# A change to a kernel

A Trainium2 kernel in raw Bass. Each change is traced through the code before it is run; then its result is given, and at the end why.

## The inputs

From the reference program:

~~~python
kernel_name = 'mk_adaln_d2_jaxref_r4_621a87'
~~~

The reference program's inputs, by name, type and shape:

~~~text
L0_attn_x: float32 [4, 1024, 256]
L0_attn_W_in: float32 [256, 1024]
L0_attn_conv_w: float32 [512, 4]
L0_attn_conv_b: float32 [512]
L0_attn_W_x: float32 [512, 33]
L0_attn_dt_w: float32 [512]
L0_attn_dt_b: float32 [512]
L0_attn_A_log: float32 [512, 16]
L0_attn_D: float32 [512]
L0_attn_W_out: float32 [512, 256]
L0_ffn_Wr: float32 [256, 8]
L0_ffn_W1: float32 [8, 256, 384]
L0_ffn_W2: float32 [8, 384, 256]
L0_ffn_W3: float32 [8, 256, 384]
L0_c: float32 [4, 256]
L0_wmod: float32 [256, 1536]
L1_attn_Wqkv: float32 [3072, 256]
L1_attn_Wo: float32 [256, 1024]
L1_ffn_gate_w: float32 [16, 256]
L1_ffn_w1: float32 [16, 256, 512]
L1_ffn_w2: float32 [16, 512, 256]
L1_c: float32 [4, 256]
L1_wmod: float32 [256, 1536]
~~~

## The kernel

This version passes the check below. Parts that the changes do not touch are left out, as marked.

~~~python
from contextlib import ExitStack
import numpy as np
import concourse.bass as bass
from concourse import mybir
ALU = mybir.AluOpType
ACT = mybir.ActivationFunctionType
F32 = mybir.dt.float32
U32, I32 = mybir.dt.uint32, mybir.dt.int32
AX_X = mybir.AxisListType.X
P = 128
B, T, E = 4, 1024, 256
TILES = B * T // P
TPB = T // P
KE = E // P
EPS_LN = 1e-5
DI, NS, DC = 512, 16, 4
MD = DI // P
CH = 512
CPB = T // CH
CT = CH // P
# ... lines 21 to 27 left out
TILES0 = SLOTS0 // P
META = 4
# ... lines 30 to 55 left out
    def link(ins):
        count[0] += 1
        ins.then_inc(sem, 1)
        eng.wait_ge(sem, count[0])
# ... lines 60 to 93 left out
def phase_mamba(nc, d, sh):
    with ExitStack() as ctx:
        sb = lambda name, shape: ctx.enter_context(nc.sbuf_tensor(name, shape, F32))
        ps = lambda name, shape: ctx.enter_context(nc.psum_tensor(name, shape, F32))
        sem = ctx.enter_context(Semaphores(nc, "ss_"))
        CHUNKS, HALVES, GH = B * CPB, MD // 2, NS // 2
        HS, GS = 2 * NS, 4
        GC = HALVES * GH
        OWN = (1, 5)
        PE_GROUPS = (0, 2, 3, 1, 4, 6, 5, 7)
        OTHER = tuple(g for g in range(GH) if g not in OWN)
        NO, NV = len(OWN), len(OTHER)
# ... lines 106 to 261 left out
        def _(pe):
# ... lines 263 to 319 left out
            def turn(c, j):
                n = c * CT + j
                if j == 0:
                    for k in range(KE):
                        bank_free(c, f"turn{k}")
                pe.wait_ge(S["xn_ready"], n + 1)
                for k in range(KE):
                    mm = nc.tensor.transpose(proj_ps[k][:, j * P:(j + 1) * P], xn[:, n % CT, k * P:(k + 1) * P], sh.ident[:])
                mm.then_inc(S["xn_turned"], 1)
# ... lines 329 to 348 left out
            def turn_back(c, m):
                bank_free(c, f"back{m}")
                pe.wait_ge(S["y_taken"], c * MD + m + 1)
                bank = proj_ps[m % 2]
                for j in range(CT):
                    mm = nc.tensor.transpose(bank[:, j * P:(j + 1) * P], u[:, c % 2, m, j * P:(j + 1) * P], sh.ident[:])
                mm.then_inc(S["y_turned"], 1)
# ... lines 356 to 371 left out
            def sum_states(c, k):
                hf, g, i = k // HS, PE_GROUPS[k % HS // GS], k % GS
                par = i % 2
                first, last = k % HS < 2, k % HS >= HS - 2
# ... lines 376 to 452 left out
        def _(act):
# ... lines 454 to 457 left out
            def norm(c, j):
# ... lines 459 to 462 left out
                nc.scalar.activation(xn[:, n % CT, :], sh.x[:, n, :], ACT.Identity, bias=off[:, n:n + 1],
                                     scale=sh.rstd[:, n:n + 1]).then_inc(S["xn_ready"], 1)
            def take_turned(c, k):
# ... lines 466 to 471 left out
                nc.scalar.activation(h_in[:, c % 2, k, :], proj_ps[k][:], ACT.Identity, bias=mod_t[:, 0, k, 0, b:b + 1],
                                     scale=mod_t[:, 0, k, 1, b:b + 1]).then_inc(S["h_set"], 1)
            def take_main(c, m):
# ... lines 475 to 489 left out
                nc.scalar.activation(proj_ps[m % 2][:], proj_ps[m % 2][:], ACT.Identity, bias=sh.vecs[:, 0, m:m + 1],
                                     scale=sh.conv_w[:, m, DC - 1:DC]).then_inc(S["main_copied"], 1)
# ... lines 492 to 512 left out
            def silu_z(c):
                act.wait_ge(S["z_copied"], (c + 1) * MD)
                both = gate[:].rearrange("p (h m) t -> p h m t", m=2)[:, 0:2 + c % 2:1 + c % 2]
# ... lines 516 to 522 left out
            def take_raw(c, m):
                if m == 0:
                    act.wait_ge(S["delta_done"], c + 1)
                for dst, fun in ((delta, ACT.Relu), (u, ACT.Abs)):
                    ins = nc.scalar.activation(dst[:, c % 2, m, :], proj_ps[1][:], fun, bias=sh.vecs[:, 2, m:m + 1],
                                               scale=sh.vecs[:, 1, m:m + 1])
# ... lines 529 to 535 left out
            def decay(c, s):
# ... lines 537 to 557 left out
                nc.scalar.activation(da_ps[s % RING_DA][:], delta[:, c % 2, m, :], ACT.Exp,
                                     scale=sh.a_neg[:, m, n:n + 1]).then_inc(S["da_ready"], 1)
            def keep_own(c, hf, g):
                first = hf * HS + g * GS
                act.wait_ge(S["scanned"], scans_to(c, first + GS - 1))
                nc.scalar.copy(state[:, first:first + GS], own_h[:].rearrange("p n m t -> p (n m) t")[:, :, CH - 1]).then_inc(S["own_kept"], 1)
            def take_y(c, m):
# ... lines 565 to 568 left out
                nc.scalar.copy(u[:, c % 2, m, :], y_ps[par][:]).then_inc(S["y_taken"], 1)
            def take_out(c, pair):
                tile = c * CT + 2 * pair
                act.wait_ge(S["out_done"], c * 2 + pair + 1)
                nc.scalar.copy(sh.x[:, tile:tile + 2, :], proj_ps[pair][:].rearrange("p (i e) -> p i e", i=2)).then_inc(S["out_added"], 1)
# ... lines 574 to 654 left out
        def _(pool):
            def product(c, hf, g):
                at = groups_to(c, hf, g) - 1
                if c == 0 and g == 0:
                    pool.wait_ge(S["u_ready"], hf + 1)
                elif hf == 0 and g == 0:
                    pool.wait_ge(S["u_ready"], c + 2)
                if at == 1:
                    pool.wait_ge(S["mod_done"], 2)
                pool.wait_ge(b_loaded[at % RING_B], 16 * (at // RING_B + 1))
                if at >= RING_DBX:
                    pool.wait_ge(S["scanned"], (at - RING_DBX + 1) * GS)
                pair = u[:, c % 2, 2 * hf:2 * hf + 2, :].rearrange("p (o m) t -> p o m t", o=1).broadcast_to([P, 2, 2, CH])
                rows = b_all[:, at % RING_B].rearrange("p n (o t) -> p n o t", o=1).broadcast_to([P, 2, 2, CH])
                nc.gpsimd.tensor_tensor(dbx[:, at % RING_DBX], pair, rows, ALU.mult).then_inc(S["dbx_ready"], 1)
            def own_output(c, hf, g):
                at = groups_to(c, hf, g) - 1
                pool.wait_ge(S["scanned"], (at + 1) * GS)
                if c % CPB == 0:
                    pool.wait_ge(S["own_kept"], (c // CPB * HALVES + hf) * NO + OWN.index(g) + 1)
# ... lines 675 to 695 left out
            nc.gpsimd.memset(sh.ident[:], 0.0).then_inc(S["ident_set"], 1)
# ... lines 697 to 703 left out
            for m in range(MD):
                for j in range(DC - 1):
                    nc.gpsimd.tensor_scalar(taps[:, m, j, :], sh.ident[:], sh.conv_w[:, m, j:j + 1], None, ALU.mult).then_inc(S["taps_set"], 1)
# ... lines 707 to 724 left out
        def _(dve):
            def convolve(m, j):
                xm, w, bank = x_main[:, m % 2, j:j + CH], sh.conv_w[:, m, j:j + 1], proj_ps[m % 2][:]
# ... lines 728 to 741 left out
            def variance(n):
# ... lines 743 to 749 left out
                nc.vector.scalar_tensor_tensor(out=var, in0=var, scalar=1.0 / E, in1=dif, op0=ALU.mult, op1=ALU.add).then_inc(S["var_ready"], 1)
            def finish_norm(n):
                at = slice(*NORM_PARTS[n])
                mean, var, rstd = sh.mean[:, at], sh.var[:, at], sh.rstd[:, at]
                dve.wait_ge(S["std_ready"], n + 1)
# ... lines 755 to 760 left out
            def finish_mod(l):
# ... lines 762 to 767 left out
                link_mod(nc.vector.tensor_scalar(s, gates, 0.0, 2.0, ALU.is_ge, ALU.mult))
# ... lines 769 to 775 left out
            def scan(c, s):
# ... lines 777 to 780 left out
                if c % CPB == 1:
                    if is_own(s):
                        if i == 0:
                            dve.wait_ge(S["own_kept"], (c // CPB * HALVES + hf) * NO + OWN.index(g) + 1)
                    else:
                        dve.wait_ge(S["states_kept"], hc_at(c // CPB, s) + 1)
                h = da_ps[s % RING_DA][:]
                out = h
                if is_own(s):
                    before = (c * HALVES + hf) * NO + OWN.index(g) - 1
                    if before < 0 and i == 0:
                        dve.wait_ge(S["mod_stored"], 16)
                    elif before >= 0:
                        dve.wait_ge(S["own_summed"], before * GS + i + 1)
                    out = own_h[:, i // 2, par, :]
                nc.vector.tensor_tensor_scan(out, h, dbx[:, at % RING_DBX, i // 2, par, :], 0.0 if c % CPB == 0 else state[:, s:s + 1],
# ... lines 797 to 818 left out
            for m in range(MD):
                nc.vector.tensor_scalar(d_diag[:, m, :], sh.ident[:], sh.vecs[:, 3, m:m + 1], None, ALU.mult).then_inc(S["diag_set"], 1)
# ... lines 821 to 851 left out
def phase_route(nc, d, sh):
    NE = EXPERTS0
    RT = 4
    with ExitStack() as ctx:
        sb = lambda name, shape, dt=F32: ctx.enter_context(nc.sbuf_tensor(f"rt_{name}", shape, dt))
        ps = lambda name, shape: ctx.enter_context(nc.psum_tensor(f"rt_{name}", shape, F32))
        sem = ctx.enter_context(Semaphores(nc, "rt_"))
        gate_w = sb("gate_w", [P, KE, NE])
        half = sb("half", [P, 4, E])
        row8 = sb("row8", [P, TPB, E])
        meta, token, spare = sb("meta", [P, TILES, META]), sb("token", [P, TILES]), sb("spare", [P, 1])
        lane, block_at = sb("lane", [P, P]), sb("block_at", [P, TILES0])
        hot_lane, hot_block = sb("hot_lane", [P, 2, 2, TPB, P]), sb("hot_block", [P, 2, 2, TPB, TILES0])
# ... lines 865 to 871 stand in the diff
        rank = sb("rank", [P, TILES, NE])
        mask = sb("mask", [P, 2, TILES, NE])
        both = sb("both", [P, TILES, NE])
        iota_e = sb("iota_e", [P, TILES, NE])
        top = sb("top", [P, 2, TILES])
        idx = sb("idx", [P, TILES])
        tri = sb("tri", [P, P])
        ones = sb("ones", [P, P])
        run_on = sb("run_on", [P, NE, TILES])
        total = sb("total", [P, NE, TILES])
        before = sb("before", [P, NE, TILES])
        count = sb("count", [P, NE])
        count_i = sb("count_i", [P, NE], I32)
        padded = sb("padded", [P, NE])
        ends = sb("ends", [P, NE])
        offs = sb("offs", [P, NE])
        slot = sb("slot", [P, 2, TILES])
        wsum = sb("wsum", [P, TILES])
        tiles_at = sb("tiles_at", [P, TILES0])
# ... lines 891 to 905 stand in the diff
        def _(sp):
            sp.dma_start(gate_w[:], d["L0_ffn_Wr"].rearrange("(k p) n -> p k n", p=P)).then_inc(gate_in, 16)
            with sp.Fori(0, B) as b:
                for th in range(CPB):
                    sp.wait_ge(row_ready, b * TPB + (th + 1) * CT + 4)
                    rows = d["rows0"][bass.ds(b * T + th * CH, CH), 0:E].rearrange("(j p) e -> p j e", p=P)
                    sp.dma_start(rows, row8[:, th * CT:(th + 1) * CT, :]).then_inc(rows_copied[th], 16)
            for e in range(EXPERTS0):
                for i, name in enumerate(("L0_ffn_W1", "L0_ffn_W3")):
                    sp.dma_start(sh.w13[:, e, i], d[name][e].rearrange("(k p) f -> p k f", p=P)).then_inc(sh.e0_w_in, 16)
                sp.dma_start(sh.w2_0[:, e], d["L0_ffn_W2"][e].rearrange("(m p) f -> p m f", p=P)).then_inc(sh.e0_w_in, 16)
            sp.wait_ge(meta_ready, 1)
            with nc.allow_non_contiguous_dma(reason="four numbers a row"):
                sp.dma_start(d["rows0"][:, E:].rearrange("(t p) c -> p t c", p=P), meta[:]).then_inc(meta_stored, 16)
            for th in range(CPB):
                sp.wait_ge(rows_copied[th], 16 * B + 1)
            sp.wait_ge(meta_stored, 16)
        @block.gpsimd
        def _(pool):
            nc.gpsimd.memset(tri[:], 1.0).then_inc(pool_chain, 1)
            nc.gpsimd.memset(ones[:], 1.0).then_inc(pool_chain, 1)
            pool.wait_ge(pool_chain, 2)
            nc.gpsimd.affine_select(out=tri[:], in_=tri[:], compare_op=ALU.is_gt, fill=0.0, base=0, pattern=[[1, P]],
                                    channel_multiplier=-1).then_inc(consts_ready, 1)
            nc.gpsimd.iota(iota_e[:], pattern=[[0, TILES], [1, NE]], base=0, channel_multiplier=0,
                           allow_small_or_imprecise_dtypes=True).then_inc(consts_ready, 1)
            nc.gpsimd.memset(run_on[:], 1.0).then_inc(pool_chain, 1)
            pool.wait_ge(pool_chain, 3)
            nc.gpsimd.memset(run_on[:, :, 0:1], 0.0).then_inc(consts_ready, 1)
            nc.gpsimd.iota(tiles_at[:], pattern=[[P, TILES0]], base=0, channel_multiplier=0,
                           allow_small_or_imprecise_dtypes=True).then_inc(consts_ready, 1)
            for dst, pattern, base, step in ((token, [[P, TILES]], 1, 1), (spare, [[0, 1]], B * T + 1, 1), (lane, [[1, P]], 0, 0),
# ... lines 938 to 1008 stand in the diff
            finish_stats(nc, dve, link, sh, var_ready, std_ready)
            dve.wait_ge(sh.route_mods_in, 16)
            def row_free(b, j):
                dve.wait_ge(row_turned, b * TPB + j + 1)
                if j % CT == 0:
                    dve.wait_ge(rows_copied[j // CT], b * 16 + 1)
            norm_rows(nc, dve, sh, half, row8, half_ready, row_ready, row_free)
            over = lambda a: a.rearrange("p (t o) -> p t o", o=1).broadcast_to([P, TILES, NE])
            dve.wait_ge(score_ready, 1)
            dve.wait_ge(consts_ready, 8)
            values = logits
            for k in range(2):
                link(nc.vector.tensor_reduce(top[:, k], values[:], AX_X, ALU.max))
                link(nc.vector.tensor_tensor(cand[:], values[:], over(top[:, k]), ALU.is_lt))
                link(nc.vector.scalar_tensor_tensor(out=cand[:], in0=cand[:], scalar=float(NE), in1=iota_e[:], op0=ALU.mult, op1=ALU.add))
                chosen = meta[:, :, 3] if k == 0 else idx[:]
                link(nc.vector.tensor_reduce(chosen, cand[:], AX_X, ALU.min))
                link(nc.vector.tensor_tensor(mask[:, k], iota_e[:], over(chosen), ALU.is_equal))
                if k == 0:
                    link(nc.vector.scalar_tensor_tensor(out=scores[:], in0=mask[:, 0], scalar=-3e38, in1=values[:], op0=ALU.mult, op1=ALU.add))
                    values = scores
            nc.vector.tensor_tensor(both[:], mask[:, 0], mask[:, 1], ALU.add).then_inc(masks_ready, 1)
            nc.vector.tensor_tensor(sh.weight[:, 1], top[:, 1], top[:, 0], ALU.subtract).then_inc(gap_ready, 1)
            link(nc.vector.tensor_copy(meta[:, :, 0], token[:]))
            dve.wait_ge(exp_ready, 1)
            link(nc.vector.tensor_scalar(wsum[:], sh.weight[:, 1], 1.0, None, ALU.add))
            link(nc.vector.reciprocal(sh.weight[:, 0], wsum[:]))
# ... lines 1036 to 1057 stand in the diff
                link(nc.vector.tensor_reduce(slot[:, k], scores[:], AX_X, ALU.add))
            link(nc.vector.tensor_copy(slot_i[:], slot[:]))
            link(nc.vector.tensor_scalar(slot_i[:], slot_i[:], 7, None, ALU.arith_shift_right))
            link(nc.vector.tensor_copy(block_of[:], slot_i[:]))
            link(nc.vector.scalar_tensor_tensor(out=lane_of[:], in0=block_of[:], scalar=float(-P), in1=slot[:], op0=ALU.mult, op1=ALU.add))
            wide = lambda a, b, n: a[:, :, b * TPB:(b + 1) * TPB].rearrange("p k (t o) -> p k t o", o=1).broadcast_to([P, 2, TPB, n])
            every = lambda a, n: a[:].rearrange("p (k t o) -> p k t o", k=1, t=1).broadcast_to([P, 2, TPB, n])
            for b in range(B):
                if b >= 2:
# ... lines 1067 to 1075 stand in the diff
            for b in range(1, B):
                link(nc.vector.tensor_scalar(sh.later[:, b - 1], held[:], float(b * T), None, ALU.is_gt))
def phase_experts0(nc, d, sh):
    U = 4
    with ExitStack() as ctx:
        sb = lambda name, shape: ctx.enter_context(nc.sbuf_tensor(f"e0_{name}", shape, F32))
        ps = lambda name, shape: ctx.enter_context(nc.psum_tensor(f"e0_{name}", shape, F32))
        sem = ctx.enter_context(Semaphores(nc, "e0_"))
        w13, w2 = sh.w13, sh.w2_0
        xs = sb("xs", [P, U, ROW])
        xt = sb("xt", [P, 2, KE, P])
        w_now = sb("w_now", [P, 2, 2, KE, H0])
        act_h = sb("act_h", [P, 2, MH0, P])
        prod = sb("prod", [P, 2, MH0, P])
        ys, gate_row, weight = sb("ys", [P, U, E]), sb("gate_row", [P, U, E]), sb("weight", [P, U])
        x_ps = ps("x_ps", [P, KE, P])
        h_ps = [ps(f"h_ps{i}", [P, MH0, P]) for i in range(2)]
        g_ps = [ps(f"g_ps{i}", [P, MH0, P]) for i in range(2)]
        y_ps = [ps(f"y_ps{i}", [P, E]) for i in range(2)]
        x_in = [sem(f"x_in{i}") for i in range(U)]
        x_turned, x_copied, w_copied, h_done, silu_done, prod_done, y_done, y_copied, steps_set, weight_chain, gate_chain = (
            sem(n) for n in "x_turned x_copied w_copied h_done silu_done prod_done y_done y_copied steps_set weight_chain gate_chain".split())
        added = [sem(f"added{i}") for i in range(2)]
        block = ctx.enter_context(nc.Block())
        LOOPS = TILES0 // U
        assert TILES0 % U == 0
        def tiles(eng, body, apart=1):
            for j in range(apart * U):
                body(j, j % U, j // U)
            with eng.Fori(apart, LOOPS - 1) as q:
                for r in range(U):
                    body(q * U + r, r, q)
            for r in range(U):
                body(TILES0 - U + r, r, LOOPS - 1)
        exists = lambda j: not isinstance(j, int) or 0 <= j < TILES0
# ... lines 1111 to 1116 stand in the diff
            def gather(j):
                if j >= U:
                    pool.wait_ge(x_turned, j - U + 1)
                    pool.wait_ge(weight_chain, 2 * (j - U + 1))
                nc.gpsimd.indirect_dma_start(out=xs[:, j % U, :], out_offset=None, in_=d["rows0"],
                                             in_offset=bass.IndirectOffsetOnAxis(ap=sh.gather_i[:, j:j + 1], axis=0)).then_inc(x_in[j % U], 16)
            def add(j):
                pool.wait_ge(y_copied, j + 1)
                if j >= 2:
                    pool.wait_ge(added[j % 2], j // 2 * 16)
                nc.gpsimd.indirect_dma_start(out=d[("sums0", "more0")[j % 2]], out_offset=bass.IndirectOffsetOnAxis(ap=sh.add_i[:, j:j + 1], axis=0),
                                             in_=ys[:, j % U, :], in_offset=None, compute_op=ALU.add).then_inc(added[j % 2], 16)
# ... lines 1129 to 1131 left out
            pool.wait_ge(sh.x_stored, 16 * B * CPB)
            for j in range(TILES0 + BEHIND):
                if j + AHEAD < TILES0:
# ... lines 1135 to 1137 left out
            for i in range(2):
                pool.wait_ge(added[i], TILES0 // 2 * 16)
        @block.tensor
        def _(pe):
            def turn_x(j, r, q):
# ... lines 1143 to 1145 left out
                for k in range(KE):
                    last = nc.tensor.transpose(x_ps[:, k, :], xs[:, r, k * P:(k + 1) * P], sh.ident[:])
                last.then_inc(x_turned, 1)
            def hidden(j, r):
# ... lines 1150 to 1153 left out
                for i, out_ps in ((0, h_ps), (1, g_ps)):
                    for m in range(MH0):
                        for k in range(KE):
                            last = nc.tensor.matmul(out_ps[r % 2][:, m, :], w_now[:, r % 2, i, k, m * P:(m + 1) * P], xt[:, r % 2, k, :],
                                                    start=(k == 0), stop=(k == KE - 1))
                last.then_inc(h_done, 1)
            def output(j, r):
                e = nc.tensor.value_load(sh.owner_i[0:1, bass.ds(j, 1)], min_val=0, max_val=EXPERTS0 - 1)
# ... lines 1162 to 1164 left out
                for m in range(MH0):
                    last = nc.tensor.matmul(y_ps[r % 2][:], prod[:, r % 2, m, :], w2[:, e, m, :], start=(m == 0), stop=(m == MH0 - 1))
                last.then_inc(y_done, 1)
            def body(j, r, q):
                if exists(j + 1):
                    turn_x(j + 1, (r + 1) % U, q + (r + 1) // U)
                hidden(j, r)
                if exists(j - 1):
                    output(j - 1, (r - 1) % U)
# ... lines 1174 to 1176 left out
            output(TILES0 - 1, U - 1)
        @block.scalar
        def _(act):
            def copy_x(j, r):
                act.wait_ge(x_turned, j + 1)
                if not early(j, 2):
                    act.wait_ge(h_done, j - 1)
                nc.scalar.copy(xt[:, r % 2], x_ps[:]).then_inc(x_copied, 1)
            def copy_w(j, r):
                e = nc.scalar.value_load(sh.owner_i[0:1, bass.ds(j, 1)], min_val=0, max_val=EXPERTS0 - 1)
                if not early(j, 2):
                    act.wait_ge(h_done, j - 1)
                nc.scalar.copy(w_now[:, r % 2], w13[:, e]).then_inc(w_copied, 1)
# ... lines 1190 to 1194 left out
            def body(j, r, q):
                if exists(j + 1):
                    copy_w(j + 1, (r + 1) % U)
                    copy_x(j + 1, (r + 1) % U)
# ... lines 1199 to 1204 left out
        def _(dve):
# ... lines 1206 to 1210 left out
            def read_weight(j, r, q):
                dve.wait_ge(x_in[r], q * 16 + 16)
                if not early(j, U):
                    dve.wait_ge(y_copied, j - U + 1)
                at = weight[:, r:r + 1]
                nc.vector.scalar_tensor_tensor(out=at, in0=xs[:, r, E + 3:E + 4], scalar=sh.owner[:, bass.ds(j, 1)], in1=xs[:, r, E + 1:E + 2],
# ... lines 1217 to 1219 left out
            def gate_rows(j, r):
                for b in range(1, B):
                    before = sh.mods[:, 2, 0, :] if b == 1 else gate_row[:, r, :]
                    if b > 1:
                        dve.wait_ge(gate_chain, j * (B - 1) + b - 1)
                    nc.vector.scalar_tensor_tensor(out=gate_row[:, r, :], in0=sh.mods[:, 1, b, :], scalar=sh.later[:, b - 1, bass.ds(j, 1)], in1=before,
                                                   op0=ALU.mult, op1=ALU.add).then_inc(gate_chain, 1)
            def scale_y(j, r, q):
# ... lines 1228 to 1230 left out
                if not early(j, U):
                    dve.wait_ge(added[r % 2], (q * (U // 2) - U // 2 + r // 2 + 1) * 16)
                nc.vector.scalar_tensor_tensor(out=ys[:, r], in0=y_ps[r % 2][:], scalar=weight[:, r:r + 1], in1=gate_row[:, r, :],
                                               op0=ALU.mult, op1=ALU.mult).then_inc(y_copied, 1)
            def body(j, r, q):
# ... lines 1236 to 1238 left out
                if exists(j - 1):
                    scale_y(j - 1, (r - 1) % U, q - (1 if r < 1 else 0))
# ... lines 1241 to 1245 left out
def phase_experts1(nc, d, sh):
    S1 = CAP1 // P
    HALF = CAP1 // 2
    with ExitStack() as ctx:
        sb = lambda name, shape: ctx.enter_context(nc.sbuf_tensor(f"e1_{name}", shape, F32))
        ps = lambda name, shape: ctx.enter_context(nc.psum_tensor(f"e1_{name}", shape, F32))
        sem = ctx.enter_context(Semaphores(nc, "e1_"))
# ... lines 1253 to 1266 left out
        w1_in, w2_in, x_in = ([sem(f"{n}{i}") for i in range(2)] for n in ("w1_in", "w2_in", "x_in"))
        mods_in, consts_ready, steps_set, meta_chain, gate_chain, rows_set, added = (
            sem(n) for n in "mods_in consts_ready steps_set meta_chain gate_chain rows_set added".split())
        x_turned, x_copied, h_done, h_act, y_done, y_copied = (sem(n) for n in "x_turned x_copied h_done h_act y_done y_copied".split())
# ... lines 1271 to 1283 left out
        def _(sp):
            sp.dma_start(sh.mods[:, 2], d["mod_rows"][1, 5].partition_broadcast(P)).then_inc(mods_in, 16)
            def load(e, r, q):
                if not early(e, 2):
                    sp.wait_ge(x_turned, (e - 1) * S1)
                    sp.wait_ge(rows_set, e - 1)
                sp.dma_start(xs[:, r], d["slots1"][bass.ds(e * CAP1, CAP1), :].rearrange("(t p) f -> p t f", p=P)).then_inc(x_in[r], 16)
# ... lines 1291 to 1302 left out
        def _(pool):
            nc.gpsimd.iota(expert[:], pattern=[[1, EXPERTS1]], base=0, channel_multiplier=0,
                           allow_small_or_imprecise_dtypes=True).then_inc(consts_ready, 1)
            nc.gpsimd.iota(spare[:], pattern=[[P, S1]], base=B * T + 1, channel_multiplier=1,
                           allow_small_or_imprecise_dtypes=True).then_inc(consts_ready, 1)
# ... lines 1308 to 1316 left out
        def _(pe):
            def turn_x(e, r, q, t):
# ... lines 1319 to 1322 left out
                for k in range(KE):
                    last = nc.tensor.transpose(x_ps[(r + t) % 2][:, k, :], xs[:, r, t, k * P:(k + 1) * P], sh.ident[:])
                last.then_inc(x_turned, 1)
            def hidden(e, r, q):
                pe.wait_ge(x_copied, (e + 1) * S1)
                pe.wait_ge(w1_in[r], q * 16 + 16)
                for n in range(NH):
# ... lines 1330 to 1332 left out
                    for k in range(KE):
                        last = nc.tensor.matmul(h_ps[n % 4][:], w1[:, r, k, m * P:(m + 1) * P],
                                                xt[:, k, part * HALF:(part + 1) * HALF], start=(k == 0), stop=(k == KE - 1))
                    last.then_inc(h_done, 1)
            def output(e, r, q, t):
# ... lines 1338 to 1342 left out
                for m in range(MF1):
                    last = nc.tensor.matmul(y_ps[(r + t) % 2][:], hid[:, m, t * P:(t + 1) * P], w2[:, r, m, :],
                                            start=(m == 0), stop=(m == MF1 - 1))
                last.then_inc(y_done, 1)
# ... lines 1347 to 1366 left out
        def _(dve):
            def copy_x(e, r, t):
                dve.wait_ge(x_turned, e * S1 + t + 1)
# ... lines 1370 to 1389 left out
            def gate_rows(e, r, b):
                before = sh.mods[:, 2, 0, :]
                for t in range(S1):
                    if b > 1:
                        dve.wait_ge(gate_chain, e * (S1 * (B - 1)) + (b - 2) * S1 + t + 1)
                        before = gate_row[:, t, :]
# ... lines 1396 to 1416 left out
            dve.wait_ge(consts_ready, 2)
# ... lines 1418 to 1422 left out
def phase_attention(nc, d, sh):
# ... lines 1424 to 1427 left out
    PAIRS, NE = TPB // 2, EXPERTS1
    PIECES = 3 * CPB
    EARLY_OUT = 2
    with ExitStack() as ctx:
        sb = lambda name, shape: ctx.enter_context(nc.sbuf_tensor(f"at_{name}", shape, F32))
        ps = lambda name, shape: ctx.enter_context(nc.psum_tensor(f"at_{name}", shape, F32))
        sem = ctx.enter_context(Semaphores(nc, "at_"))
# ... lines 1435 to 1454 left out
        token = sb("token", [P, TILES])
        gate_w = sb("gate_w", [P, KE, NE])
        tri, ones = sb("tri", [P, P]), sb("ones", [P, P])
        chances, cand, rank, both, iota_e, scores = (sb(n, [P, TPB, NE]) for n in "chances cand rank both iota_e scores".split())
        mask = sb("mask", [P, 2, TPB, NE])
        run_on, plus, before = (sb(n, [P, NE, TPB]) for n in "run_on plus before".split())
# ... lines 1461 to 1549 left out
        def bank(n):
# ... lines 1551 to 1554 left out
        def _(pe):
            for name in ("qk_done", "qk_ready", "out_added", "pv_done", "attn_ready", "copied0", "copied1", "h_copied"):
                pe.sem_inc(S[name], 1)
            pe.sem_inc(S["row_turned"], 4)
            pe.wait_ge(sh.att_w_in, 16)
            pe.wait_ge(S["w_o_in"], 16)
            def turn_rows(nb, j):
# ... lines 1562 to 1565 left out
                for k in range(KE):
                    last = nc.tensor.transpose(qk_ps[:, k * P:(k + 1) * P], rows[:, j % 4, k * P:(k + 1) * P], sh.ident[:])
                last.then_inc(S["row_turned"], 1)
            def turn_pair(rb, pair):
                pe.wait_ge(S["r_row_ready"], rb * TPB + 2 * pair + 2)
                for j in range(2):
                    for k in range(KE):
                        last = nc.tensor.transpose(qk_ps[:, (j * KE + k) * P:(j * KE + k + 1) * P], r_rows[:, 2 * pair + j, k * P:(k + 1) * P],
                                                   sh.ident[:])
                last.then_inc(S["r_turned_done"], 1)
            def logits(rb, pair):
                pe.wait_ge(S["r_turn_copied"], rb * PAIRS + pair + 1)
                for j in range(2):
                    for k in range(KE):
                        last = nc.tensor.matmul(qk_ps[:, j * NE:(j + 1) * NE], r_turned[:, j, k, :], gate_w[:, k, :],
# ... lines 1581 to 1585 left out
                nc.tensor.matmul(qk_ps[:, TPB * NE:2 * TPB * NE], ones[:], both[:], start=True, stop=True).then_inc(S["ranked"], 1)
# ... lines 1587 to 1591 left out
            def batch(b, first_batch, last_batch):
                def project(h, i):
# ... lines 1594 to 1598 left out
                    if i < 4:
                        for k in range(KE):
                            last = nc.tensor.matmul(out, w_qkv[:, k, h, i // 2, :], h_b[:, i % 2, k, :], start=(k == 0), stop=(k == KE - 1))
                    else:
                        for t in range(CT):
                            at = slice(t * P, (t + 1) * P)
                            for k in range(KE):
                                last = nc.tensor.matmul(out[:, at], h_b[:, i % 2, k, at], w_qkv[:, k, h, 2, :], start=(k == 0), stop=(k == KE - 1))
# ... lines 1607 to 1618 left out
                def turn(n):
                    i = n % TPB
                    pe.wait_ge(S["normed"], b * N + n + 1)
                    for half in range(i // CT + 1):
                        pe.wait_ge(S[f"copied{half}"], (b * N + n + 1) if half == 0 else (b * (N // 2) + n // TPB * CT + i - CT + 1))
                        for j in range(half * CT, min(i + 1, (half + 1) * CT)):
                            last = nc.tensor.transpose(pt_ps[half][:, j % CT, :], probs[:, n % 3, j * P:(j + 1) * P], sh.ident[:])
                        last.then_inc(S[f"turned{half}"], 1)
# ... lines 1627 to 1730 left out
                def copy_turned(n):
                    i = n % TPB
                    for half in range(i // CT + 1):
                        m = min(i + 1, (half + 1) * CT) - half * CT
                        act.wait_ge(S[f"turned{half}"], (b * N + n + 1) if half == 0 else (b * (N // 2) + n // TPB * CT + i - CT + 1))
                        if n >= TPB and i % CT == 0 and half == 0:
                            act.wait_ge(S["pv_done"], b * (2 * HEADS) + n // CT)
                        at = slice(i % CT * P, (i % CT + 1) * P)
                        nc.scalar.copy(pt[i // CT][:, half * CT:half * CT + m, at], pt_ps[half][:, 0:m, :]).then_inc(S[f"copied{half}"], 1)
# ... lines 1740 to 1777 left out
                def link(ins):
                    count[0] += 1
                    ins.then_inc(S[f"stats{which}_chain"], 1)
                    dve.wait_ge(S[f"stats{which}_chain"], nb * STATS_OPS + count[0])
# ... lines 1782 to 1827 left out
                    v.tensor_tensor(both[:], mask[:, 0], mask[:, 1], ALU.add).then_inc(S["masks_ready"], 1)
# ... lines 1829 to 1868 left out
                dve.wait_ge(S["row_turned"], tile + 1)
                nc.vector.scalar_tensor_tensor(out=rows[:, j % 4, :], in0=sh.x[:, tile, :], scalar=sh.mean[:, bass.ds(tile, 1)],
                                               in1=sh.mods[:, 1, nb, :], op0=ALU.subtract, op1=ALU.mult).then_inc(S["half_ready"], 1)
                dve.wait_ge(S["half_ready"], tile + 1)
# ... lines 1873 to 1954 left out
                    nc.vector.tensor_tensor(sh.x[:, tile, :], sh.x[:, tile, :], gated[:, t % 2, :], ALU.add).then_inc(S["chain"], 1)
                    dve.wait_ge(S["chain"], tile + 1)
# ... lines 1957 to 1968 left out
    sh = Shared()
    with ExitStack() as ctx:
        sb = lambda name, shape, dt=F32: ctx.enter_context(nc.sbuf_tensor(name, shape, dt))
        sh.x = sb("x", [P, TILES, E])
        sh.mods = sb("mods", [P, 3, B, E])
        sh.ident = sb("ident", [P, P])
        sh.stats = sb("stats", [P, TILES, 6])
        sh.mean, sh.var, sh.rstd, sh.dif = (sb(name, [P, TILES]) for name in ("mean", "var", "rstd", "dif"))
        sh.slot_of = sb("slot_of", [P, 2, TILES], U32)
        sh.weight = sb("weight", [P, 2, TILES])
# ... lines 1979 to 1990 left out
        sh.w_qkv = sb("w_qkv", [P, KE, HEADS, 3, DH])
        sh.att_w_in = ctx.enter_context(Semaphores(nc, "aw_"))("loaded")
# ... lines 1993 to 2044 left out
~~~

## The check

Each version is built for the chip and then run in the instruction-level simulator with its race detector on. The run must end, and the outputs must be finite and agree with the reference within bounds. A version can fail by a data race, a semaphore race, a deadlock, NaN or inf, wrong values, a read of memory that it has not written, or a refusal by the build. The simulator fills memory that was never written with NaN and refuses most reads of bytes that still belong to an earlier tile. The race detector takes semaphore waits and drains, with what follows from them, as order. Queue order serves between TensorE's matmuls and transposes, except in the row-tile case below; on another engine it does not order a compute instruction's write after an earlier compute instruction's read, whatever the distance. It also counts as data races, when nothing orders them, two engines on one PSUM bank and 32-partition quadrant, reads included; two matmuls from different row tiles of one tiling mode into one bank and quadrant; and two Pool instructions in which different Q7 cores both read or both write the same 16 partitions, the cores being counted from each operand's start partition. A wait on an engine's compute instruction covers its earlier compute instructions. Most reads of SBUF or PSUM bytes last written under another tensor's name are refused, padding included.

## Change 1, to the kernel above

~~~diff
--- before.py
+++ after.py
@@ -865,7 +865,10 @@
         slot_i = sb("slot_i", [P, 2, TILES], I32)
         lane_of, block_of = sb("lane_of", [P, 2, TILES]), sb("block_of", [P, 2, TILES])
         held, empty = sb("held", [P, TILES0]), sb("empty", [P, TILES0])
-        h_tr = sb("h_tr", [P, RT, KE, P])
+        GT = CT
+        GROUPS = TILES // GT
+        h_tr = hot_lane[:, 0].rearrange("p k t c -> p (k t c)").rearrange("p (g k c) -> p g k c", g=2, k=KE)
+        tall = hot_lane[0:NE, 1].rearrange("p k t c -> p (k t c)").rearrange("p (g c) -> p g c", g=4)
         logits = sb("logits", [P, TILES, NE])
         scores = sb("scores", [P, TILES, NE])
         cand = sb("cand", [P, TILES, NE])
@@ -891,15 +894,17 @@
         owner = sh.owner
         turned = [ps(f"turned{i}", [P, KE, P]) for i in range(RT)]
         logit_ps = ps("logit_ps", [P, TPB, NE])
-        tri_ps, tot_ps = ps("tri_ps", [P, TILES, NE]), ps("tot_ps", [P, TILES, NE])
-        held_ps = ps("held_ps", [P, TILES0])
-        blocks_ps, blocks = turned[0][0:TILES0, 0, :], h_tr[0:TILES0, 0, 0, :]
-        (gate_in, var_ready, std_ready, chain, half_ready, row_ready, row_turned, turn_copied, logits_done,
-         logits_copied, consts_ready, score_ready, masks_ready, ranked, gap_ready, exp_ready, meta_ready, meta_stored, lane_hot, block_hot, block_set, map_done, map_copied, held_done,
+        wide_ps = [ps(f"wide_ps{i}", [P, GT * P]) for i in range(2)]
+        tall_ps = [bank[0:NE, :] for bank in wide_ps]
+        tri_ps, tot_ps = (bank[:, 0:TILES * NE].rearrange("p (t e) -> p t e", e=NE) for bank in wide_ps)
+        held_ps = turned[1][:, 0, 0:TILES0]
+        blocks_ps, blocks = turned[0][0:TILES0, 0, :], h_tr[0:TILES0, 0, 0, 0:P]
+        (gate_in, var_ready, std_ready, chain, half_ready, row_ready, row_turned, turn_copied, tall_done, tall_copied, logits_done,
+         logits_copied, consts_ready, score_ready, masks_ready, ranked, gap_ready, exp_ready, meta_ready, meta_stored, lane_hot, block_hot, block_set, second_set, map_done, map_copied, held_done,
          pool_chain) = (
-            sem(n) for n in ("gate_in var_ready std_ready chain half_ready row_ready row_turned turn_copied logits_done "
+            sem(n) for n in ("gate_in var_ready std_ready chain half_ready row_ready row_turned turn_copied tall_done tall_copied logits_done "
                              "logits_copied consts_ready score_ready masks_ready ranked gap_ready exp_ready "
-                             "meta_ready meta_stored lane_hot block_hot block_set map_done map_copied held_done pool_chain").split())
+                             "meta_ready meta_stored lane_hot block_hot block_set second_set map_done map_copied held_done pool_chain").split())
         rows_copied = [sem(f"rows_copied{th}") for th in range(CPB)]
         block = ctx.enter_context(nc.Block())
         @block.sync
@@ -938,71 +943,102 @@
                                              (block_at, [[1, TILES0]], 0, 0)):
                 nc.gpsimd.iota(dst[:], pattern=pattern, base=base, channel_multiplier=step,
                                allow_small_or_imprecise_dtypes=True).then_inc(consts_ready, 1)
-            of_token = lambda b: token[:, b * TPB:(b + 1) * TPB].rearrange("p (k t o) -> p k t o", k=1, o=1).broadcast_to([P, 2, TPB, TILES0])
+            of_token = lambda b: token[:, b * TPB:(b + 1) * TPB].rearrange("p (t o) -> p t o", o=1).broadcast_to([P, TPB, TILES0])
             for b in range(B):
                 pool.wait_ge(block_hot, b + 1)
-                nc.gpsimd.tensor_tensor(hot_block[:, b % 2], hot_block[:, b % 2], of_token(b), ALU.mult).then_inc(block_set, 1)
+                nc.gpsimd.tensor_tensor(hot_block[:, b % 2, 0], hot_block[:, b % 2, 0], of_token(b), ALU.mult).then_inc(block_set, 1)
         @block.scalar
         def _(act):
             act.wait_ge(var_ready, 1)
             nc.scalar.activation(sh.var[:], sh.var[:], ACT.Sqrt).then_inc(std_ready, 1)
-            with act.Fori(0, B) as b:
-                for j in range(TPB):
-                    act.wait_ge(row_turned, b * TPB + j + 1 + TPB)
-                    act.wait_ge(logits_done, b * TPB + j + 1)
-                    nc.scalar.copy(h_tr[:, j % RT], turned[j % RT][:]).then_inc(turn_copied, 1)
-                act.wait_ge(logits_done, b * TPB + TPB + RT)
-                nc.scalar.copy(logits[:, bass.ds(b * TPB, TPB), :], logit_ps[:]).then_inc(logits_copied, 1)
-            act.wait_ge(logits_copied, B + 1)
+            def copy_turned(t):
+                g = t // GT
+                act.wait_ge(row_turned, t + 1 + TPB)
+                if t % GT == 0 and g >= 2:
+                    act.wait_ge(tall_done, g - 1)
+                nc.scalar.copy(h_tr[:, g % 2, :, t % GT * P:(t % GT + 1) * P], turned[t % RT][:]).then_inc(turn_copied, 1)
+            def copy_tall(g):
+                act.wait_ge(tall_done, g + 1)
+                if g >= 2:
+                    act.wait_ge(logits_done, g - 1)
+                nc.scalar.copy(tall[:, g % 2, :], tall_ps[g % 2]).then_inc(tall_copied, 1)
+            def copy_logits(b):
+                act.wait_ge(logits_done, (b + 1) * CPB)
+                nc.scalar.copy(logits[:, b * TPB:(b + 1) * TPB, :], logit_ps[:]).then_inc(logits_copied, 1)
+            for g in range(GROUPS + 2):
+                for i in range(GT):
+                    if g < GROUPS:
+                        copy_turned(g * GT + i)
+                    if i == 1 and 1 <= g <= GROUPS:
+                        copy_tall(g - 1)
+                if g >= 2 and (g - 1) % CPB == 0:
+                    copy_logits((g - 1) // CPB - 1)
+            act.wait_ge(logits_copied, B)
             act.sem_inc(score_ready, 1)
             act.wait_ge(gap_ready, 1)
             nc.scalar.activation(sh.weight[:, 1], sh.weight[:, 1], ACT.Exp).then_inc(exp_ready, 1)
+            act.wait_ge(consts_ready, 8)
+            for b in range(B):
+                act.wait_ge(block_hot, b + 1)
+                for j in range(TPB):
+                    t = b * TPB + j
+                    at = hot_block[:, b % 2, 1, j, :]
+                    nc.scalar.activation(at, at, ACT.Copy, scale=token[:, t:t + 1]).then_inc(second_set, 1)
             act.wait_ge(map_done, B)
             nc.scalar.copy(blocks, blocks_ps).then_inc(map_copied, 1)
         @block.tensor
         def _(pe):
             pe.sem_inc(row_turned, TPB)
-            pe.sem_inc(logits_done, RT)
-            pe.sem_inc(turn_copied, RT)
             pe.sem_inc(row_ready, 4)
-            pe.sem_inc(logits_copied, 1)
             for th in range(CPB):
                 pe.sem_inc(rows_copied[th], 1)
             pe.wait_ge(gate_in, 16)
-            with pe.Fori(0, B) as b:
-                def turn(j):
-                    pe.wait_ge(row_ready, b * TPB + j + 5)
-                    pe.wait_ge(turn_copied, b * TPB + j + 1)
-                    for k in range(KE):
-                        last = nc.tensor.matmul(turned[j % RT][:, k, :], row8[:, j, k * P:(k + 1) * P], sh.ident[:], start=True, stop=True)
-                    last.then_inc(row_turned, 1)
-                def product(j):
-                    pe.wait_ge(turn_copied, b * TPB + j + RT + 1)
-                    if j == 0:
-                        pe.wait_ge(logits_copied, b + 1)
-                    for k in range(KE):
-                        last = nc.tensor.matmul(logit_ps[:, j, :], h_tr[:, j % RT, k, :], gate_w[:, k, :],
-                                                start=(k == 0), stop=(k == KE - 1))
-                    last.then_inc(logits_done, 1)
-                for j in range(TPB + 2):
-                    if j < TPB:
-                        turn(j)
-                    if j >= 2:
-                        product(j - 2)
+            def turn(t):
+                pe.wait_ge(row_ready, t + 5)
+                if t >= RT:
+                    pe.wait_ge(turn_copied, t - RT + 1)
+                for k in range(KE):
+                    last = nc.tensor.matmul(turned[t % RT][:, k, :], row8[:, t % TPB, k * P:(k + 1) * P], sh.ident[:], start=True, stop=True)
+                last.then_inc(row_turned, 1)
+            def product(g):
+                pe.wait_ge(turn_copied, (g + 1) * GT)
+                if g >= 2:
+                    pe.wait_ge(tall_copied, g - 1)
+                for k in range(KE):
+                    last = nc.tensor.matmul(tall_ps[g % 2], gate_w[:, k, :], h_tr[:, g % 2, k, :], start=(k == 0), stop=(k == KE - 1))
+                last.then_inc(tall_done, 1)
+            def turn_back(g):
+                pe.wait_ge(tall_copied, g + 1)
+                if g % CPB == 0 and g >= CPB:
+                    pe.wait_ge(logits_copied, g // CPB)
+                for i in range(GT):
+                    last = nc.tensor.transpose(logit_ps[:, g % CPB * GT + i, :], tall[:, g % 2, i * P:(i + 1) * P], sh.ident[0:NE, 0:NE])
+                last.then_inc(logits_done, 1)
+            for g in range(GROUPS):
+                for i in range(GT):
+                    turn(g * GT + i)
+                    if i == 0 and g >= 1:
+                        product(g - 1)
+                    if i == 2 and g >= 1:
+                        turn_back(g - 1)
+            product(GROUPS - 1)
+            turn_back(GROUPS - 1)
             pe.wait_ge(masks_ready, 1)
             pe.wait_ge(consts_ready, 1)
-            nc.tensor.matmul(tri_ps[:], tri[:], both[:], start=True, stop=True).then_inc(ranked, 1)
-            nc.tensor.matmul(tot_ps[:], ones[:], both[:], start=True, stop=True).then_inc(ranked, 1)
+            nc.tensor.matmul(tri_ps, tri[:], both[:], start=True, stop=True).then_inc(ranked, 1)
+            nc.tensor.matmul(tot_ps, ones[:], both[:], start=True, stop=True).then_inc(ranked, 1)
             for b in range(B):
                 pe.wait_ge(lane_hot, b + 1)
                 pe.wait_ge(block_set, b + 1)
                 for k in range(2):
+                    if k == 1:
+                        pe.wait_ge(second_set, (b + 1) * TPB)
                     for j in range(TPB):
                         last = nc.tensor.matmul(blocks_ps, hot_block[:, b % 2, k, j, :], hot_lane[:, b % 2, k, j, :],
                                                 start=(b == 0 and k == 0 and j == 0), stop=(b == B - 1 and k == 1 and j == TPB - 1))
                 last.then_inc(map_done, 1)
             pe.wait_ge(map_copied, 1)
-            nc.tensor.transpose(held_ps[:], blocks, sh.ident[0:TILES0, 0:TILES0]).then_inc(held_done, 1)
+            nc.tensor.transpose(held_ps, blocks, sh.ident[0:TILES0, 0:TILES0]).then_inc(held_done, 1)
         @block.vector
         def _(dve):
             link = link_on(dve, chain)
@@ -1036,22 +1072,17 @@
             link(nc.vector.tensor_tensor(meta[:, :, 2], sh.weight[:, 1], sh.weight[:, 0], ALU.mult))
             nc.vector.tensor_tensor(meta[:, :, 1], sh.weight[:, 0], meta[:, :, 2], ALU.subtract).then_inc(meta_ready, 1)
             dve.wait_ge(ranked, 2)
-            link(nc.vector.tensor_copy(total[:], tot_ps[:].rearrange("p t e -> p e t")))
+            link(nc.vector.tensor_copy(total[:], tot_ps.rearrange("p t e -> p e t")))
             flat = lambda a: a.rearrange("p e t -> p (e t)")
             link(nc.vector.tensor_tensor_scan(flat(before[:]), flat(run_on[:]), flat(total[:]), 0.0, ALU.mult, ALU.add))
             link(nc.vector.tensor_copy(count[:], before[:, :, TILES - 1]))
             link(nc.vector.tensor_tensor(before[:], before[:], total[:], ALU.subtract))
-            link(nc.vector.tensor_tensor(rank[:], tri_ps[:], before[:].rearrange("p e t -> p t e"), ALU.add))
+            link(nc.vector.tensor_tensor(rank[:], tri_ps, before[:].rearrange("p e t -> p t e"), ALU.add))
             link(nc.vector.tensor_scalar(count_i[:], count[:], float(P - 1), None, ALU.add))
             link(nc.vector.tensor_scalar(count_i[:], count_i[:], 7, 7, ALU.arith_shift_right, ALU.logical_shift_left))
             link(nc.vector.tensor_copy(padded[:], count_i[:]))
             link(nc.vector.tensor_tensor_scan(ends[:], ones[:, 0:NE], padded[:], 0.0, ALU.mult, ALU.add))
             link(nc.vector.tensor_tensor(offs[:], ends[:], padded[:], ALU.subtract))
-            link(nc.vector.tensor_scalar(owner[:], tiles_at[:], ends[:, 0:1], None, ALU.is_ge))
-            for e in range(1, NE - 1):
-                link(nc.vector.scalar_tensor_tensor(out=owner[:], in0=tiles_at[:], scalar=ends[:, e:e + 1], in1=owner[:],
-                                                    op0=ALU.is_ge, op1=ALU.add))
-            link(nc.vector.tensor_copy(sh.owner_i[:], owner[:]))
             link(nc.vector.tensor_tensor(cand[:], rank[:], offs[:].rearrange("p (o e) -> p o e", o=1).broadcast_to([P, TILES, NE]), ALU.add))
             for k in range(2):
                 link(nc.vector.tensor_tensor(scores[:], mask[:, k], cand[:], ALU.mult))
@@ -1067,9 +1098,14 @@
                     dve.wait_ge(map_done, b - 1)
                 nc.vector.tensor_tensor(hot_block[:, b % 2], wide(block_of, b, TILES0), every(block_at, TILES0), ALU.is_equal).then_inc(block_hot, 1)
                 nc.vector.tensor_tensor(hot_lane[:, b % 2], wide(lane_of, b, P), every(lane, P), ALU.is_equal).then_inc(lane_hot, 1)
+            link(nc.vector.tensor_scalar(owner[:], tiles_at[:], ends[:, 0:1], None, ALU.is_ge))
+            for e in range(1, NE - 1):
+                link(nc.vector.scalar_tensor_tensor(out=owner[:], in0=tiles_at[:], scalar=ends[:, e:e + 1], in1=owner[:],
+                                                    op0=ALU.is_ge, op1=ALU.add))
+            link(nc.vector.tensor_copy(sh.owner_i[:], owner[:]))
             dve.wait_ge(held_done, 1)
-            link(nc.vector.tensor_scalar(sh.gather_i[:], held_ps[:], -1.0, 0.0, ALU.add, ALU.max))
-            link(nc.vector.tensor_copy(held[:], held_ps[:]))
+            link(nc.vector.tensor_scalar(sh.gather_i[:], held_ps, -1.0, 0.0, ALU.add, ALU.max))
+            link(nc.vector.tensor_copy(held[:], held_ps))
             link(nc.vector.tensor_scalar(empty[:], held[:], 0.0, None, ALU.is_equal))
             link(nc.vector.scalar_tensor_tensor(out=empty[:], in0=empty[:], scalar=spare[:, 0:1], in1=held[:], op0=ALU.mult, op1=ALU.add))
             link(nc.vector.tensor_scalar(sh.add_i[:], empty[:], -1.0, None, ALU.add))
@@ -1111,6 +1147,7 @@
         early = lambda j, n: isinstance(j, int) and j < n
         @block.sync
         def _(sp):
+            sp.wait_ge(x_turned, U)
             sp.dma_start(sh.w_qkv[:], d["wqkvT"].rearrange("(k p) (h c f) -> p k h c f", p=P, h=HEADS, c=3)).then_inc(sh.att_w_in, 16)
         @block.gpsimd
         def _(pool):
~~~

### Trace

1. Hunks in order.
 - `h_tr` becomes a view of `hot_lane[:, 0]`, and `tall` a view of `hot_lane[0:NE, 1]`; `GT`, `GROUPS` are new.
 - PSUM: `tri_ps`, `tot_ps`, `held_ps` go; `wide_ps` (two banks) arrives, and `held_ps` views `turned[1]`. Semaphores `tall_done`, `tall_copied`, `second_set` are new.
 - Pool multiplies only half 0 of `hot_block`.
 - ScalarE: unrolled `copy_turned`, `copy_tall`, `copy_logits`, then per-tile scaling of half 1.
 - TensorE: initial increments of `logits_done`, `turn_copied`, `logits_copied` go; `turn`, `product`, `turn_back` are unrolled, and a `second_set` wait is added.
 - VectorE: views without `[:]`; the `owner` block moves after the hot loops.
 - Experts phase: SP waits `x_turned` >= U before loading `w_qkv`.

2. Constants: T = 1024 and CH = 512 give CPB = 2; CT = 4, TPB = 8, TILES = 32, KE = 2, so GT = 4, GROUPS = 8. `hot_lane[:, 0]` holds 2*8*128 = 2048 elements per partition; split g=2, k=2 this leaves c = 512 = GT*P. `tall` splits the other 2048 into 4 rows of 512 and uses rows 0 and 1. Shapes agree, and every alias of those SBUF bytes carries the `hot_lane` name.

3. PSUM count: four `turned`, `logit_ps` and two `wide_ps` make seven tensors; the passing kernel had eight. A 512-column fp32 output is 2 KiB, exactly one bank, within the matmul limit the Trainium skill gives on its PSUM page. `product` gives `gate_w[:, k, :]`.T times `h_tr`, [NE, 512]; `turn_back` transposes [NE, 128] to [128, NE] with an NE by NE identity. Legal.

4. Does `h_tr` get overwritten too early? `copy_turned(8)` writes slot 0 (g = 2) after `tall_done` >= 1, the end of `product(0)`. `copy_tall(2)` waits `logits_done` >= 1, the end of `turn_back(0)`. `product(2)` waits `tall_copied` >= 1 before rewriting `tall_ps[0]`. `turn(4)` waits `turn_copied` >= 1. Each reuse has its wait.

5. Counter offsets: `row_turned` keeps its initial 8, so `copy_turned(t)` waiting t + 9 means `turn(t)` is done. `row_ready` keeps 4, so t + 5 means row t is written. `turn_copied`, `logits_done` and `logits_copied` start at 0, and the new waits are written for 0: ScalarE ends on `logits_copied` >= B. Offsets are consistent.

6. Is the interleaving of the two in-order streams free of a cycle? TensorE for group g issues `turn(4g)`, `product(g-1)`, `turn(4g+1)`, `turn(4g+2)`, `turn_back(g-1)`, `turn(4g+3)`. ScalarE for group g issues `copy_turned(4g)`, `copy_turned(4g+1)`, `copy_tall(g-1)`, `copy_turned(4g+2)`, `copy_turned(4g+3)`, and then perhaps `copy_logits`.

7. First trips. g = 0: turns 0 to 3, copies 0 to 3. g = 1: `turn(4)` needs copy 0; `product(0)` needs `turn_copied` >= 4, which copies 0 to 3 supply. `copy_tall(0)` needs `tall_done` 1, given. `turn_back(0)` needs `tall_copied` 1, given by a copy after copy 5, whose `turn(5)` precedes `turn_back(0)`. It proceeds. g = 2: `product(1)`, `copy_tall(1)`, `turn_back(1)` likewise; its g argument is 1, so there is no `logits_copied` wait. After it `logits_done` = 2.

8. Group g = 3, TensorE: `turn(12)`, `product(2)` (needs `turn_copied` 12 and `tall_copied` 1), `turn(13)`, `turn(14)`, then `turn_back(2)`. That has `if g % CPB == 0 and g >= CPB: pe.wait_ge(logits_copied, g // CPB)`, with g = 2: wait for `logits_copied` >= 1. The removed `pe.sem_inc(logits_copied, 1)` no longer supplies a 1. Only `copy_logits(0)` can.

9. Where is `copy_logits(0)`? `if g >= 2 and (g - 1) % CPB == 0: copy_logits((g - 1) // CPB - 1)`. At g = 2, (1) % 2 = 1, skipped. At g = 3, 2 % 2 = 0 and the index is 2 // 2 - 1 = 0. This `if` stands at the level of `for i in range(GT)`, so it runs after all four i, after `copy_turned(15)`.

10. Can `copy_turned(15)` finish? It waits `row_turned` >= 15 + 1 + 8 = 24. The count then is 8 from the initial increment plus 15 for turns 0 to 14 = 23. The 24th comes from `turn(15)`, which TensorE issues at i = 3, after the `turn_back(2)` of i = 2. A sequencer wait holds everything behind it in that stream. So TensorE waits for `logits_copied` 1, ScalarE waits for `row_turned` 24 ahead of the copy that would give it, and neither moves.

11. Could another line release it? `logits_copied` is incremented only in `copy_logits`; `row_turned` only by the initial 8 and by `turn`. VectorE and SP only wait on `row_turned` or `rows_copied`; VectorE feeds `row_ready`, which does not help. No register or data value enters, so the cycle of step 10 occurs on every schedule.

12. Remaining places. `second_set`: ScalarE scales `hot_block[:, b % 2, 1, j, :]` after `block_hot` b + 1 and after `consts_ready` 8 (all eight constants, `token` included); TensorE waits (b + 1) * 8 before k = 1. VectorE's rewrite at b = 2 waits `map_done` 1, which follows that. Pool touches half 0 only. Closed.

13. `hot_lane` is first overwritten by VectorE after `ranked` 2, which follows `turn_back(7)` on TensorE; `tri_ps` and `tot_ps` reuse banks whose last reader gave `tall_copied` 8. `held_ps` reuses `turned[1]` after all copies. The `owner` move keeps `ends` and `tiles_at` intact, and the printed lines show nobody reading `owner` between. In the experts phase the SP wait for `x_turned` 4 depends on gathers by Pool, not on this load. All of this is unreached.

14. Weighing: operands, banks and slot reuse up to group 3 hold, so no build refusal or race is forecast ahead of the stall. The certain fault is the cycle in the first phase of routing: `turn_back(2)` waits on `copy_logits(0)`, which stands behind `copy_turned(15)`, which needs `turn(15)`, queued behind `turn_back(2)`. The forecast is a hang.

Verdict before the run: it deadlocks (chance of passing: 3 in 100).

### Result

The version deadlocked.

~~~text
DeadlockException: Deadlock detected!
simulate(): machine quiescent with 19 timeline(s) still parked — deadlock:
  core 0 I-10238: parked on SemWait { wait: SyncWait { sync_type: semaphore, id: 125, ant_name: Some("rt_block_hot"), wait_mode: sem_ge_imm, wait_value: Some(1), wait_reg: None }, receive_overhead_ns: 35 }
  core 0 I-10289: parked on SemWait { wait: SyncWait { sync_type: semaphore, id: 110, ant_name: Some("rt_row_turned"), wait_mode: sem_ge_imm, wait_value: Some(24), wait_reg: None }, receive_overhead_ns: 8 }
  core 0 I-10477: parked on SemWait { wait: SyncWait { sync_type: semaphore, id: 115, ant_name: Some("rt_logits_copied"), wait_mode: sem_ge_imm, wait_value: Some(1), wait_reg: None }, receive_overhead_ns: 29 }
[cut]
~~~

## Trying a fix

Step 10 found this cycle: `rt_row_turned` 24 is ScalarE's wait in `copy_turned(15)`, and `rt_logits_copied` 1 is TensorE's in `turn_back(2)`. The message is cut. `copy_logits(0)` must precede `copy_turned(15)`; moving it to the group's start supplies this and keeps the bank guard.

~~~diff
--- before.py
+++ after.py
@@ -967,4 +967,6 @@
                 nc.scalar.copy(logits[:, b * TPB:(b + 1) * TPB, :], logit_ps[:]).then_inc(logits_copied, 1)
             for g in range(GROUPS + 2):
+                if g >= 2 and (g - 1) % CPB == 0:
+                    copy_logits((g - 1) // CPB - 1)
                 for i in range(GT):
                     if g < GROUPS:
@@ -972,6 +974,4 @@
                     if i == 1 and 1 <= g <= GROUPS:
                         copy_tall(g - 1)
-                if g >= 2 and (g - 1) % CPB == 0:
-                    copy_logits((g - 1) // CPB - 1)
             act.wait_ge(logits_copied, B)
             act.sem_inc(score_ready, 1)
~~~

At g = 3, `copy_logits(0)` needs `logits_done` 2 from `turn_back(1)`, which TensorE issues in group 2 and which needs only `copy_tall(1)`, already issued. Groups 5 and 7 repeat this, and g = 9 takes the last copy after `turn_back(7)`. No count or buffer changes. The remaining risk is a fault in the later stages that never ran: the shared `hot_lane` bytes, the reused banks or the `second_set` scaling; the traced waits cover them. Chance of passing: 87 in 100.

The patched version passed the check.

The pass confirms that the wait cycle is gone and that the later stages of routing hold in the simulator; the patched version was not run on a chip. The patch cures the fault with every wait kept. It gives up little: `copy_turned(12)` now follows `copy_logits(0)`, but its own `turn(12)` already stood behind `turn_back(1)`. Placing the copy after any of the first three `copy_turned` calls would serve too.

## Why change 1 failed

The rule comes from the code and the message: no later instruction of a stream can satisfy a wait ahead of it. Before the change, ScalarE's copy of one batch of logits stood ahead of every `turned` copy of the next batch, and all the products it needed were issued before the first product that reused `logit_ps`. The Trainium skill on debugging hangs lists unsatisfiable semaphore waits as a cause, so a chip would hang too (not run).

The trace in hindsight. The forecast of a hang was right, and steps 8 to 10 decided it. Step 8 mentions the removed increment of `logits_copied`, but its loss is not the fault: the old wait was for b + 1 and the new one is for `g // CPB`, so the offset went from both sides. Step 11 is false in "VectorE and SP only wait on `row_turned` or `rows_copied`": SP's row stores increment `rows_copied[th]` by 16. Its conclusion stands, because neither ScalarE nor TensorE waits on that semaphore in the cycle. Step 13's remark that `x_turned` 4 depends on Pool's gathers leans partly on left-out lines of `turn_x`. The doubts closed in steps 12 and 13 lie past the stall; the patched version keeps those lines and passes with them, in the simulator only.

To carry over. When a loop over two engines is unrolled and software-pipelined, write both issue orders for the first trip that reuses a single buffer. Check that the copy freeing it does not stand behind a wait that needs work queued after the reuse.
